# A change to a kernel

A Trainium2 kernel in raw Bass. Each change is traced through the code before it is run; then its result is given, and at the end why.

## The inputs

From the reference program:

~~~python
kernel_name = 'mk_prb_d2_jaxref_r8_8b8ce5'
~~~

The reference program's inputs, by name, type and shape:

~~~text
L0_attn_x: float32 [8, 512, 128]
L0_attn_w_qkv: float32 [384, 128]
L0_attn_b_qkv: float32 [384]
L0_attn_w_out: float32 [128, 128]
L0_attn_b_out: float32 [128]
L0_ffn_Ws1: float32 [128, 64]
L0_ffn_Ws2: float32 [64, 128]
L0_ffn_W1: float32 [8, 128, 64]
L0_ffn_W2: float32 [8, 64, 128]
L0_ffn_Wr: float32 [128, 8]
L1_attn_w_in: float32 [384, 128]
L1_attn_w_out: float32 [128, 128]
L1_attn_beta: float32 [16, 11]
L1_ffn_gamma_light: float32 [128]
L1_ffn_wq_light: float32 [128, 512]
L1_ffn_wkv_light: float32 [128, 1024]
L1_ffn_wo_light: float32 [512, 128]
L1_ffn_q_routing_token: float32 [128]
L1_ffn_kv_routing_token: float32 [128]
L1_ffn_gamma_heavy: float32 [128]
L1_ffn_wq_heavy: float32 [128, 512]
L1_ffn_wkv_heavy: float32 [1024, 128]
L1_ffn_wo_heavy: float32 [512, 128]
~~~

## The kernel

This version passes the check below. Parts that the changes do not touch are left out, as marked.

~~~python
import math
from contextlib import ExitStack
import concourse.bass as bass
from concourse import mybir
from concourse.alu_op_type import AluOpType as ALU
ACT = mybir.ActivationFunctionType
F32 = mybir.dt.float32
BF16 = mybir.dt.bfloat16
I32 = mybir.dt.int32
AX = mybir.AxisListType
P = 128
B, S, D = 8, 512, 128
T = S // P
H0, HD0 = 16, 8
NEG = -1e30
# ... lines 16 to 21 left out
class Chain:
    def __init__(self, eng, sem, turn=0, per=0):
        self.eng, self.sem, self.base, self.per, self.n = eng, sem, turn * per, per, 0
    def __call__(self, ins, held=None):
        self.n += 1
        ins.then_inc(self.sem, 1)
        self.eng.wait_ge(self.sem, self.base + self.n)
# ... lines 29 to 36 left out
    for _ in range(2):
# ... lines 38 to 40 left out
class Mem:
    def __init__(self, nc, ctx, phase=""):
        self.nc, self.ctx, self.phase, self.sems = nc, ctx, phase, []
    def sb(self, name, shape, dt=F32):
        return self.ctx.enter_context(self.nc.sbuf_tensor(self.phase + name, shape, dt))
    def sem(self, name):
        sem = self.ctx.enter_context(self.nc.semaphore(self.phase + name))
        self.sems.append(sem.num)
        return sem
LATE_LOADS = 11
BETA_FACTOR = (1.0, 1.0, 1.0, 4.0, 1.0, 4.0, 1.0, 4.0, 1.0, 8.0, 2.0)
# ... lines 52 to 175 stand in the diff
    return max(value, 1) if isinstance(value, int) else value
def pipelined(eng, turn, plan):
    for i in range(-2, B):
        turn(i, plan(i >= 0, -1 <= i < B - 1, i < B - 2, i), i % 2)
MAX_UNITS = [(3, (h,)) for h in range(4)] + [(2, (h,)) for h in range(4)] + [(1, (0, 1)), (1, (2, 3)), (0, (0, 1, 2, 3))]
GROUPS = H0 // 4
N_MAX = GROUPS * len(MAX_UNITS)
EXP_UNITS = ([[(h, 0, 0)] for h in range(4)] + [[(h, 1, 0), (h, 3, 3 * P)] for h in range(4)]
             + [[(h, 2, 0), (h + 1, 2, 2 * P)] for h in (0, 2)])
N_GRP = len(EXP_UNITS)
N_EXP = GROUPS * N_GRP
SLOTS = 3
PT_SLOTS = 8
QUAD_ENDS = (3, 7, 9)
QUADS = len(QUAD_ENDS)
N_PV = GROUPS * QUADS
# ... lines 192 to 201 stand in the diff
        return 1 if idx[0] < N_MAX // 2 else 0
    if name in ("parts", "minus_max"):
        return 1 if idx[0] < GROUPS // 2 else 0
    return AHEAD[name]
def l0_plan(p2, p1, front, i=None):
# ... lines 207 to 212 stand in the diff
    step = (end - first) / N_MAX
    for half, wanted in ((1, p2), (0, p1)):
        for k in range(N_MAX // 2) if wanted else ():
            put(first + (k + (1 - half) * N_MAX // 2) * step, "max", half * N_MAX // 2 + k)
# ... lines 217 to 228 left out
    if p2:
        first, end = L0_AT["scores"]
# ... lines 231 to 239 left out
def layer0(nc, g, w):
    with ExitStack() as ctx:
        m = Mem(nc, ctx, "l0_")
        ps = g.ps
# ... lines 244 to 251 left out
        qS, kS = g.qS, g.kS
# ... lines 253 to 260 left out
        mpart_full = m.sb("mpart", [P, T, P], BF16)
        mpart = mpart_full[:, :, 0:12].rearrange("p t (c h) -> p t c h", c=3)
        mT = m.sb("mT", [12, S], BF16)
        PT = m.sb("PT", [P, PT_SLOTS, S])
# ... lines 265 to 268 left out
        (xn_made, turned, xnT_made, qk_proj, full_made, rest_made, second_made, split, stored, laid, laid_late,
         v_proj, v_made, h_proj, relu, squared, l_proj, l_made, scored, maxed, m_made, m_turned, mT_made, mlaid,
         st_made, exped, pv_done, OT_made, OT_turned, o_made, o_turned, oT_made, acc_made, x_made, x_bias, xnT_kept) = loop_sems = tuple(
            m.sem(n) for n in (
# ... lines 273 to 275 left out
        rows_set, rows_laid, v_set, m_clear, bq_made, dch_pre, dch_post, held = (
            m.sem(n) for n in "rows_set rows_laid v_set m_clear bq_made dch_pre dch_post held".split())
        BANK_M, BANK_S, BANK_O = 7, 2, 5
        BANKS_MAX = (0, 1, 6)
        by_feature = nc.dram_tensor("by_feature", [2, 3, P, S], BF16).ap()
        LOADS = 2 * len(Q_PART) + 1
# ... lines 282 to 302 stand in the diff
                        sp.wait_ge(split, upto(b, 2, n + 1))
                        sp.wait_ge(laid, upto(b, 16 * LOADS, 0))
                        sp.wait_ge(laid_late, upto(b, 16 * LOADS, 0))
                        sp.dma_start(by_feature[n].rearrange("c p s -> p c s"), part[:, n, :, :]).then_inc(stored, 16)
                    elif name == "lay_out":
# ... lines 308 to 311 left out
                        sp.dma_start(qS[a][ROW_MAX:ROW_MAX + 3, half, :], none[:].to_broadcast([3, H0 // 2, S])).then_inc(landed, 16)
                        for rows, side, parts in ((qS[a], 0, Q_PART), (kS[a], 1, K_PART)):
                            for r, c in enumerate(parts):
                                sp.dma_start(rows[HD0 * r:HD0 * r + HD0, half, :],
                                             by_feature[side, c].rearrange("(h d) s -> d h s", d=HD0)[:, half, :]).then_inc(landed, 16)
            pipelined(sp, turn, l0_plan)
# ... lines 318 to 335 stand in the diff
                    n = idx[0] if idx else 0
                    if name == "hidden":
                        pool.wait_ge(relu, upto(b, 1, 1))
                        pool.wait_ge(acc_made, upto(b - 1, 1, 0))
                        pool.tensor_tensor(h2[1 - a][:], hr[:], hr[:], ALU.mult).then_inc(squared, 1)
# ... lines 341 to 345 left out
                    elif name == "turn":
                        pool.wait_ge(xnT_made, upto(b, 1, 1))
                        pool.sem_inc(held, 1)
                        pool.tensor_copy(g.xnT_all[:, bass.ds(b * S, S)], xnT[:]).then_inc(xnT_kept, 1)
# ... lines 350 to 356 stand in the diff
                    name, *idx = [step for step in l0_plan(i > 0, i >= 0, i < B - 1) if step[0] in EMPTIED][-1]
                    before.append((name, i - 1 + ahead(name, idx), idx[0] if idx else 0))
                for name, *idx in plan:
                    b = i + ahead(name, idx)
                    n = idx[0] if idx else 0
                    if name in EMPTIED:
                        for last, of, k in before:
                            sem, per = EMPTIED[last]
                            pe.wait_ge(sem, upto(of, per, k + 1))
                        before = [(name, b, n)]
                    if name == "turn":
                        pe.wait_ge(xn_made, upto(b, 1, 1))
# ... lines 369 to 376 stand in the diff
                            ins = pe.matmul(ps[:, BANK_M, t * P:(t + 1) * P], lhsT=xnT[:, t * P:(t + 1) * P], rhs=g.wt[:, 2, :],
# ... lines 378 to 383 stand in the diff
                            ins = pe.matmul(ps[:, BANK_M, t * 8:(t + 1) * 8], lhsT=xnT[:, t * P:(t + 1) * P], rhs=g.wr[:],
                                            start=True, stop=True)
                        ins.then_inc(l_proj, 1)
                    elif name == "max":
# ... lines 388 to 393 stand in the diff
                        if n == N_MAX // 2:
                            pe.wait_ge(laid_late, upto(b, 16 * LOADS, 16 * LOADS))
                        pe.wait_ge(maxed, upto(b, N_MAX, n - 2))
                        bank = BANKS_MAX[(b * N_MAX + n) % 3]
                        q, k = qS[b % 2], kS[b % 2]
# ... lines 399 to 425 left out
                    elif name == "weigh":
                        grp, quad = divmod(n, QUADS)
# ... lines 428 to 433 left out
                        first = grp * N_GRP + (QUAD_ENDS[quad - 1] + 1 if quad else 0)
                        parts = [(kt, hh, u, c) for u in range(first, end + 1) for hh, kt, c in EXP_UNITS[u % N_GRP]]
# ... lines 436 to 449 left out
                    elif name == "out_project":
                        pe.wait_ge(oT_made, upto(b, 1, 1))
                        pe.wait_ge(squared, upto(b, 1, 1))
                        for t in range(T):
                            out = ps[:, BANK_M, t * P:(t + 1) * P]
                            pe.matmul(out, lhsT=oT[:, t * P:(t + 1) * P], rhs=g.wt[:, 3, :], start=True, stop=False)
                            ins = pe.matmul(out, lhsT=h2[a][:, t * P:(t + 1) * P], rhs=g.ws2[:], start=False, stop=True)
                        ins.then_inc(acc_made, 1)
# ... lines 458 to 463 stand in the diff
                for name, *idx in plan:
                    b = i + ahead(name, idx)
                    n = idx[0] if idx else 0
                    if name == "turn":
                        act.wait_ge(turned, upto(b, 1, 1))
                        act.wait_ge(l_proj, upto(b, 1, 0))
                        act.wait_ge(xnT_kept, upto(b, 1, 0))
                        act.copy(xnT[:], ps[:, BANK_M, :]).then_inc(xnT_made, 1)
# ... lines 472 to 478 left out
                    elif name == "split" and idx[1] == 0:
                        act.wait_ge(rest_made, upto(b, 2, n + 1))
                        act.copy(part[:, n, 1, :], rest[:]).then_inc(second_made, 1)
# ... lines 482 to 485 left out
                    elif name == "minus_max":
                        act.wait_ge(m_turned, upto(b, GROUPS, n + 1))
                        act.wait_ge(mlaid, upto(b, 16 * GROUPS, 16 * n))
                        act.copy(mT[:], ps[:, BANK_M, :].bitcast(BF16)[0:12, 0:S]).then_inc(mT_made, 1)
                    elif name == "scores":
                        act.wait_ge(st_made, upto(b, N_EXP, n + 1))
                        act.wait_ge(pv_done, upto(b, N_PV, quad_of(n - PT_SLOTS) + 1))
                        act.activation(PT[:, n % PT_SLOTS, :], ps[:, BANK_S + n % SLOTS, :], ACT.Exp).then_inc(exped, 1)
                    elif name == "weigh" and n % QUADS == QUADS - 1:
# ... lines 495 to 497 left out
                        act.copy(OT[:], ps[:, BANK_O, :]).then_inc(OT_made, 1)
                    elif name == "out_turn":
                        act.wait_ge(o_turned, upto(b, 1, 1))
                        act.wait_ge(acc_made, upto(b, 1, 0))
                        act.copy(oT[:], ps[:, BANK_M, :]).then_inc(oT_made, 1)
# ... lines 503 to 508 stand in the diff
                for name, *idx in plan:
# ... lines 510 to 517 stand in the diff
                        for t in range(T):
# ... lines 519 to 524 stand in the diff
                        dve.wait_ge(turned, upto(b, 1, 0))
                        for t in range(T):
                            ins = dve.tensor_scalar(xn[:, t, :], g.xs[:, bass.ds(b * T + t, 1), :], mv[:, t, 0:1],
                                                    rstd[:, 1, t:t + 1], ALU.subtract, ALU.mult)
                        ins.then_inc(xn_made, 1)
                    elif name == "split" and idx[1] == 0:
                        dve.wait_ge(full_made, upto(b, 2, n + 1))
                        dve.wait_ge(split, upto(b, 2, n))
                        dve.tensor_tensor(rest[:], full[:], part[:, n, 0, :], ALU.subtract).then_inc(rest_made, 1)
                    elif name == "split":
# ... lines 535 to 541 stand in the diff
                            ins = dve.tensor_tensor(va[1 - a][:, t, :, 0:HD0],
                                                    ps[:, BANK_M, t * P:(t + 1) * P].rearrange("p (h d) -> p h d", h=H0),
                                                    g.bv[:].rearrange("p (h d) -> p h d", h=H0), ALU.add)
                        ins.then_inc(v_made, 1)
                    elif name == "logits":
# ... lines 547 to 549 left out
                    elif name == "max":
                        grp, u = divmod(n, len(MAX_UNITS))
                        qt, heads = MAX_UNITS[u]
# ... lines 553 to 575 left out
                    elif name == "out_project":
                        dve.wait_ge(acc_made, upto(b, 1, 1))
                        dve.wait_ge(x_bias, upto(b, 1, 1))
                        x_b = g.xs[:, bass.ds(b * T, T), :]
                        dve.tensor_tensor(x_b, ps[:, BANK_M, :].rearrange("p (t d) -> p t d", t=T), x_b,
# ... lines 581 to 586 stand in the diff
        m = Mem(nc, ctx, "gt_")
        top = m.sb("top8", [P, N, 8])
        d = m.sb("gate_d", [P, 4, N])
        total = m.sb("gate_total", [P, 1])
        topped, exped, dch, counted, summed, flagged = (m.sem(n) for n in "topped exped dch counted summed flagged".split())
        block = ctx.enter_context(nc.Block())
        @block.vector
        def _(dve):
            link = Chain(dve, dch)
            for t in range(N):
                ins = dve.max(top[:, t, :], g.logits[:, t, :])
            link(ins)
            dve.tensor_tensor(d[:, 0, :], top[:, :, 1], top[:, :, 0], ALU.subtract).then_inc(topped, 1)
            dve.wait_ge(exped, 1)
            link(dve.tensor_scalar(d[:, 2, :], d[:, 1, :], 1.0, None, ALU.add))
            link(dve.reciprocal(d[:, 3, :], d[:, 2, :]))
            link(dve.tensor_scalar(d[:, 3, :], d[:, 3, :], 1.0, None, ALU.is_ge))
            link(dve.tensor_tensor(g.gate[:], g.logits[:], top[:, :, 0:1].to_broadcast([P, N, 8]), ALU.is_equal))
            link(dve.tensor_tensor(g.gate[:], g.gate[:],
                                   d[:, 3, :].rearrange("p (n a) -> p n a", a=1).to_broadcast([P, N, 8]), ALU.mult))
            dve.tensor_reduce(total[:], g.gate[:], AX.XY, ALU.add).then_inc(counted, 1)
            dve.wait_ge(summed, 1)
            dve.tensor_copy(g.any_gate[:], g.ps[:, 0, 0:1]).then_inc(flagged, 1)
            dve.wait_ge(flagged, 1)
        @block.scalar
        def _(act):
            act.wait_ge(topped, 1)
            act.activation(d[:, 1, :], d[:, 0, :], ACT.Exp).then_inc(exped, 1)
        @block.sync
        def _(sp):
            sp.wait_ge(g.late_loaded, 16 * LATE_LOADS)
        @block.gpsimd
        def _(pool):
            pool.sem_clear(g.spent_sems)
        @block.tensor
        def _(pe):
            pe.wait_ge(counted, 1)
            pe.matmul(g.ps[:, 0, 0:1], lhsT=g.ones[:], rhs=total[:], start=True, stop=True).then_inc(summed, 1)
def routed_experts(nc, g):
    with ExitStack() as ctx:
        m = Mem(nc, ctx, "ex_")
        ps = g.ps
# ... lines 629 to 636 left out
        block = ctx.enter_context(nc.Block())
        @block.sync
        def _(sp):
            for turns in (added, g_turned, gated, squared, y_made):
                sp.sem_inc(turns, 1)
        @block.gpsimd
        def _(pool):
            with pool.If(pool.value_load(g.any_gate[0:1, 0:1]) > 0):
                pool.memset(esel[:], 1.0).then_inc(e_set, 1)
                pool.wait_ge(e_set, 1)
                pool.affine_select(out=esel[:], in_=esel[:], compare_op=ALU.is_equal, fill=0.0, base=0,
                                   pattern=[[-2, 4], [-1, 2], [0, 64]], channel_multiplier=1).then_inc(e_set, 1)
        @block.tensor
        def _(pe):
            with pe.If(pe.value_load(g.any_gate[0:1, 0:1]) > 0):
                pe.wait_ge(e_set, 2)
                with pe.Fori(0, B) as i:
                    pe.wait_ge(gate_copied, i + 1)
                    for t in range(T):
                        ins = pe.transpose(ps[0:8, 0, t * P:(t + 1) * P], gate[:, t, :], g.ident[:])
                    ins.then_inc(g_turned, 1)
                    pe.wait_ge(gT_made, i + 1)
                    for c in range(4):
                        pe.wait_ge(squared, i * 4 + c + 1)
                        pe.matmul(ps[:, 1 + c % 2, :], lhsT=g.w1[:, 2 * c:2 * c + 2, :],
                                  rhs=g.xnT_all[:, bass.ds(i * S, S)], start=True, stop=True).then_inc(h_made, 1)
                        pe.wait_ge(gated, i * 4 + c + 1)
                        pe.matmul(ps[:, 3 + c % 2, :], lhsT=esel[:, c, :, :], rhs=gT[:], start=True,
                                  stop=True).then_inc(spread, 1)
                    pe.wait_ge(gated, i * 4 + 4 + 1)
                    pe.wait_ge(added, i + 1)
                    for t in range(T):
                        for c in range(4):
                            ins = pe.matmul(ps[:, 5, t * P:(t + 1) * P], lhsT=r2[:, c, t * P:(t + 1) * P], rhs=g.w2[:, c, :],
                                            start=c == 0, stop=c == 3)
                    ins.then_inc(y_made, 1)
        @block.scalar
        def _(act):
            with act.If(act.value_load(g.any_gate[0:1, 0:1]) > 0):
                with act.Fori(0, B) as i:
                    act.wait_ge(g_turned, i + 2)
                    act.copy(gT[:], ps[0:8, 0, :]).then_inc(gT_made, 1)
                    for c in range(4):
                        act.wait_ge(h_made, i * 4 + c + 1)
                        act.wait_ge(gated, i * 4 + 1)
                        act.activation(r[:, c, :], ps[:, 1 + c % 2, :], ACT.Relu).then_inc(relu_made, 1)
        @block.vector
        def _(dve):
            with dve.If(dve.value_load(g.any_gate[0:1, 0:1]) > 0):
                with dve.Fori(0, B) as i:
                    dve.wait_ge(g_turned, i + 1)
                    dve.tensor_copy(gate[:], g.gate[:, bass.ds(i * T, T), :]).then_inc(gate_copied, 1)
                    dve.wait_ge(y_made, i + 1)
                    for c in range(4):
                        dve.wait_ge(relu_made, i * 4 + c + 1)
                        dve.tensor_tensor(r2[:, c, :], r[:, c, :], r[:, c, :], ALU.mult).then_inc(squared, 1)
                        dve.wait_ge(spread, i * 4 + c + 1)
                        dve.wait_ge(squared, i * 4 + c + 2)
                        dve.tensor_tensor(r2[:, c, :], r2[:, c, :], ps[:, 3 + c % 2, :], ALU.mult).then_inc(gated, 1)
                    dve.wait_ge(y_made, i + 2)
                    x_b = g.xs[:, bass.ds(i * T, T), :]
                    dve.tensor_tensor(x_b, ps[:, 5, :].rearrange("p (t d) -> p t d", t=T), x_b, ALU.add).then_inc(added, 1)
                dve.wait_ge(added, B + 1)
KEEP = (256, 128)
# ... lines 701 to 705 left out
ROUTES = 2 * B
# ... lines 707 to 709 left out
PICKED = {B - 4: 9, B - 3: 9, B - 2: 10, B - 1: PICKS - 28}
CUT_TURNS = B - 4
def routing_slots(i):
# ... lines 713 to 722 left out
    else:
        first = sum(count for turn, count in PICKED.items() if turn < i)
# ... lines 725 to 778 left out
def layer1(nc, g):
    HL, HDL = 8, 64
    with ExitStack() as ctx:
        m = Mem(nc, ctx, "l1_")
        ps = g.ps
# ... lines 784 to 804 left out
        PT = m.sb("PT", [P, 2, S])
# ... lines 806 to 818 left out
        var, rstd, norm, fine, tmp = (ob[:, 2, k * B * T:(k + 1) * B * T] for k in range(5))
# ... lines 820 to 846 left out
        DONE = {"turn_xn": xn_turned, "turn_xr": xr_turned, "cheb_k": k_proj, "cheb_q": q_proj, "cheb_v": v_proj,
                "local_q": lq_proj, "local_k": lk_proj, "local_v": lv_proj, "sum_keys": kv_prod, "cheb_out": c_out,
                "cheb_project": c_proj}
        EMPTIED = {"turn_xn": (xnT_made, 1), "turn_xr": (xlT_made, 1), "cheb_k": (raw_made, 2), "cheb_q": (raw_made, 2),
# ... lines 851 to 864 left out
        block = ctx.enter_context(nc.Block())
# ... lines 866 to 876 left out
        def _(sp):
            for sem in loop_sems:
                sp.sem_inc(sem, PRIME)
            for b in range(B):
                sp.wait_ge(s_out, b + 1)
                sp.dma_start(g.s_dram[:, b, :], s_rows[b]).then_inc(s_stored, 16)
            def turn(i, plan, a):
                for name, n in plan:
                    if name == "fetch":
                        sp.wait_ge(s_stored, 16 * B)
                        sp.dma_start(s[:], g.s_dram.rearrange("r b (e n) -> (r b e) n", e=8)).then_inc(s_loaded, 16)
                    elif name == "score":
                        sp.wait_ge(score_made, 1)
                        sp.dma_start(g.sc_dram.rearrange("r (e n) -> (r e) n", e=8), E[:]).then_inc(score_out, 16)
                        sp.wait_ge(score_out, 16)
                        sp.dma_start(sc[:], g.sc_dram).then_inc(score_in, 16)
            pipelined(sp, turn, l1_plan)
        @block.gpsimd
        def _(pool):
            pool.memset(tk[:, 0, :, :], 1.0).then_inc(ones_set, 1)
            pool.memset(tq[:, 0, :], 1.0).then_inc(ones_set, 1)
            for a in range(2):
                pool.memset(lv[a][:], 1.0).then_inc(ones_set, 1)
            pool.memset(minus[:], -ROOT2).then_inc(ones_set, 1)
# ... lines 901 to 1144 left out
        def _(dve):
# ... lines 1146 to 1173 left out
            def turn(i, plan, a):
                nxt = 1 - a
                link = chains.setdefault(i < 0, Chain(dve, dch_pre if i < 0 else dch_post))
                for name, n in plan:
# ... lines 1178 to 1322 left out
                    elif name == "pick":
# ... lines 1324 to 1326 left out
                        rows = slice(0, ROUTES) if n < KEEP[1] // 8 else slice(0, B)
# ... lines 1328 to 1353 left out
def heavy(nc, g, out):
    HL, HDL = 8, 64
    NK, NQ = KEEP
    KT = NK // P
    with ExitStack() as ctx:
        m = Mem(nc, ctx, "hv_")
        ps = g.ps
# ... lines 1361 to 1370 left out
        PT = m.sb("PT", [P, 2, KT, S])
# ... lines 1372 to 1384 left out
        DONE = {"gather": (gathered, xg_made, 1), "turn_xg": (xg_turned, xgT_made, 1), "turn_pick": (pick_turned, pickT_made, 1),
                "kept_q": (q_proj, q_made, 1), "kept_k": (k_proj, k_made, 2), "kept_v": (v_proj, v_made, 2),
                "scatter": (scattered, x_made, 1)}
        block = ctx.enter_context(nc.Block())
# ... lines 1389 to 1391 left out
        def _(sp):
            for sem in loop_sems:
                sp.sem_inc(sem, PRIME)
            def turn(i, plan, a):
                for name, n in plan:
                    b = batch_of(i, name)
                    if name == "scatter":
                        sp.wait_ge(x_made, upto(b, 1, 1))
                        sp.dma_start(out[bass.ds(b, 1)].rearrange("b (t p) d -> p (b t) d", p=P),
                                     g.xs[:, bass.ds(b * T, T), :]).then_inc(stored, 16)
            pipelined(sp, turn, heavy_plan)
            sp.wait_ge(stored, 16 * B)
        @block.gpsimd
        def _(pool):
            for a in range(2):
                pool.memset(v[a][:], 1.0).then_inc(ones_set, 1)
        @block.tensor
        def _(pe):
            def turn(i, plan, a):
                last = {} if i < 0 else {BANK["scatter", 0]: ("scatter", 0, i - 1)}
                for name, n in plan:
                    b = batch_of(i, name)
                    if name in DONE:
                        bank = BANK[name, n]
                        if bank in last:
                            of, k_last, b_last = last[bank]
                            _, emptied, per = DONE[of]
# ... lines 1419 to 1439 left out
                    elif name == "kept_k":
                        for c in range(2):
                            first = (2 * n + c) * P
# ... lines 1443 to 1453 left out
                    if name == "scores":
# ... lines 1455 to 1458 left out
                        rows = slice(64 * n, 64 * n + 64)
# ... lines 1460 to 1495 left out
        def _(act):
            def turn(i, plan, a):
                nxt = 1 - a
                for name, n in plan:
                    b = batch_of(i, name)
                    if name in ("gather", "turn_xg", "kept_q", "kept_k"):
                        done, _, per = DONE[name]
# ... lines 1503 to 1532 left out
        def _(dve):
            dve.wait_ge(ones_set, 2)
            chains = {}
            def turn(i, plan, a):
# ... lines 1537 to 1585 left out
class Shared:
    def __init__(self, nc, ctx):
        m = Mem(nc, ctx)
        self.ps = ctx.enter_context(nc.psum_tensor("ps", [P, 8, 512], F32))
        self.xs = m.sb("xs", [P, B * T, P])
        self.ident = m.sb("ident", [P, P])
        self.identb = m.sb("identb", [P, P], BF16)
        self.maskb = m.sb("maskb", [P, 2, P], BF16)
        self.ones = m.sb("ones", [P, P])
        self.blk = m.sb("blk", [P, P])
        self.iota = m.sb("iota", [P, 256])
        self.mbeta = m.sb("mbeta", [P, 11, 32])
        self.wt = m.sb("wt", [P, 7, P])
        self.wout4 = m.sb("wout4", [P, 4, P])
        self.wkh, self.wvh = m.sb("wkh", [P, 512]), m.sb("wvh", [P, 512])
        self.ws1, self.ws2, self.wr = m.sb("ws1", [P, P]), m.sb("ws2", [P, P]), m.sb("wr", [P, 8])
        self.w1, self.w2 = m.sb("w1", [P, 8, 64]), m.sb("w2", [P, 4, P])
        self.bqkv, self.bv, self.bo = m.sb("bqkv", [P, 3]), m.sb("bv", [P, P]), m.sb("bo", [P, P])
        self.gl, self.gh, self.tok = m.sb("gl", [P, 1]), m.sb("gh", [P, 1]), m.sb("tok", [P, 2])
        self.wql, self.wkvl, self.wol = m.sb("wql", [P, 512]), m.sb("wkvl", [P, 1024]), m.sb("wol", [P, 4, P])
        self.wqh, self.woh = m.sb("wqh", [P, 512]), m.sb("woh", [P, 4, P])
        self.logits = m.sb("logits", [P, B * T, 8])
# ... lines 1608 to 1610 left out
        self.spent_sems = range(0)
        self.x_loaded, self.late_loaded = m.sem("x_loaded"), m.sem("late_loaded")
# ... lines 1613 to 1617 left out
def build(nc, w, out):
    with ExitStack() as ctx:
        g = Shared(nc, ctx)
        with ExitStack() as first:
# ... lines 1622 to 1628 stand in the diff
        layer1(nc, g)
        heavy(nc, g, out)
_INS = ['L0_attn_x', 'L0_attn_w_qkv', 'L0_attn_b_qkv', 'L0_attn_w_out', 'L0_attn_b_out', 'L0_ffn_Ws1', 'L0_ffn_Ws2',
        'L0_ffn_W1', 'L0_ffn_W2', 'L0_ffn_Wr', 'L1_attn_w_in', 'L1_attn_w_out', 'L1_attn_beta', 'L1_ffn_gamma_light',
        'L1_ffn_wq_light', 'L1_ffn_wkv_light', 'L1_ffn_wo_light', 'L1_ffn_q_routing_token',
# ... lines 1634 to 1648 left out
~~~

## The check

Each version is built for the chip and then run in the instruction-level simulator with its race detector on. The run must end, and the outputs must be finite and agree with the reference within bounds. A version can fail by a data race, a semaphore race, a deadlock, NaN or inf, wrong values, a read of memory that it has not written, or a refusal by the build. The simulator fills memory that was never written with NaN and refuses most reads of bytes that still belong to an earlier tile.

## Change 1, to the kernel above

~~~diff
--- before.py
+++ after.py
@@ -52,124 +52,6 @@
 ROOT2 = 2.0 ** 0.5
 SQUARES = ((2, 1, ROOT2, 0.0), (4, 2, ROOT2, -ROOT2), (6, 3, 2.0 * ROOT2, 0.0), (8, 4, ROOT2, -ROOT2))
 PRODUCTS = ((3, 2, -1.5, 1), (5, 2, -1.0, 3), (7, 4, -1.0, 3), (9, 6, -1.0, 3), (10, 4, -1.0, 6))
-def setup(nc, g, w):
-    with ExitStack() as ctx:
-        m = Mem(nc, ctx)
-        nat = m.sb("nat", [P, 16, P])
-        loaded, w_loaded, ident_made, ident_b, turned, moved, made, beta_ld, mb, rows_clear, rep_made, padded = (m.sem(n) for n in (
-            "loaded", "w_loaded", "ident_made", "ident_b", "turned", "moved", "made", "beta_ld", "mb", "rows_clear", "rep_made", "padded"))
-        g.spent_sems = range(min(m.sems), max(m.sems) + 1)
-        rep = m.sb("rep", [P, 4, 4, 32])
-        betac = m.sb("betac", [P, 11])
-        blk4 = m.sb("blk4", [P, 32])
-        block = ctx.enter_context(nc.Block())
-        ps = g.ps
-        @block.sync
-        def _(sp):
-            with nc.allow_non_contiguous_dma(reason="columns of small vectors"):
-                sp.dma_start(nat[:, 0:3, :], w["L0_attn_w_qkv"].rearrange("(c p) d -> p c d", p=P)).then_inc(w_loaded, 16)
-                sp.dma_start(nat[:, 3, :], w["L0_attn_w_out"]).then_inc(w_loaded, 16)
-                sp.dma_start(nat[:, 4:7, :], w["L1_attn_w_in"].rearrange("(c p) d -> p c d", p=P)).then_inc(w_loaded, 16)
-                sp.dma_start(nat[:, 7, :], w["L1_attn_w_out"]).then_inc(w_loaded, 16)
-                sp.dma_start(nat[:, 8:16, :], w["L1_ffn_wkv_heavy"].rearrange("(c p) d -> p c d", p=P)).then_inc(w_loaded, 16)
-                n = 0
-                x = w["L0_attn_x"].rearrange("b (t p) d -> p (b t) d", p=P)
-                for dst, src in (
-                    (g.xs[:, 0:2 * T, :], x[:, 0:2 * T, :]),
-                    (g.ws1[:, 0:64], w["L0_ffn_Ws1"]), (g.ws2[0:64, :], w["L0_ffn_Ws2"]), (g.wr[:], w["L0_ffn_Wr"]),
-                    (g.bqkv[:], w["L0_attn_b_qkv"].rearrange("(c p) -> p c", p=P)),
-                    (g.bv[:], w["L0_attn_b_qkv"][2 * P:3 * P].rearrange("(a d) -> a d", a=1).to_broadcast([P, P])),
-                    (g.bo[:], w["L0_attn_b_out"].rearrange("(a d) -> a d", a=1).to_broadcast([P, P])),
-                ):
-                    sp.dma_start(dst, src).then_inc(loaded, 16)
-                    n += 1
-                sp.dma_start(betac[:], w["L1_attn_beta"].rearrange("h (a m) -> h a m", a=1)
-                             .to_broadcast([H0, HD0, 11])).then_inc(beta_ld, 16)
-            sp.wait_ge(loaded, 16 * n)
-        @block.scalar
-        def _(act):
-            with nc.allow_non_contiguous_dma(reason="columns of small vectors"):
-                x = w["L0_attn_x"].rearrange("b (t p) d -> p (b t) d", p=P)
-                act.dma_start(g.xs[:, 2 * T:B * T, :], x[:, 2 * T:B * T, :]).then_inc(g.x_loaded, 16)
-                for dst, src in (
-                    (g.w1[:], w["L0_ffn_W1"].rearrange("e d f -> d e f")),
-                    (g.w2[:], w["L0_ffn_W2"].rearrange("(c e) f d -> (e f) c d", e=2)),
-                    (g.gl[:], w["L1_ffn_gamma_light"].rearrange("(p a) -> p a", a=1)),
-                    (g.gh[:], w["L1_ffn_gamma_heavy"].rearrange("(p a) -> p a", a=1)),
-                    (g.tok[:, 0:1], w["L1_ffn_kv_routing_token"].rearrange("(p a) -> p a", a=1)),
-                    (g.tok[:, 1:2], w["L1_ffn_q_routing_token"].rearrange("(p a) -> p a", a=1)),
-                    (g.wql[:], w["L1_ffn_wq_light"]), (g.wkvl[:], w["L1_ffn_wkv_light"]),
-                    (g.wol[:], w["L1_ffn_wo_light"].rearrange("(c p) d -> p c d", p=P)),
-                    (g.wqh[:], w["L1_ffn_wq_heavy"]),
-                    (g.woh[:], w["L1_ffn_wo_heavy"].rearrange("(c p) d -> p c d", p=P)),
-                ):
-                    act.dma_start(dst, src).then_inc(g.late_loaded, 16)
-        @block.gpsimd
-        def _(pool):
-            pool.memset(g.ident[:], 1.0).then_inc(made, 1)
-            pool.memset(g.maskb[:], 0.0).then_inc(made, 1)
-            pool.memset(g.ones[:], 1.0).then_inc(made, 1)
-            pool.memset(g.blk[:], 1.0).then_inc(made, 1)
-            pool.wait_ge(made, 4)
-            pool.affine_select(out=g.ident[:], in_=g.ident[:], compare_op=ALU.is_equal, fill=0.0, base=0,
-                               pattern=[[-1, P]], channel_multiplier=1).then_inc(ident_made, 1)
-            pool.affine_select(out=g.maskb[:, 0, :], in_=g.maskb[:, 0, :], compare_op=ALU.is_ge, fill=NEG, base=0,
-                               pattern=[[-1, P]], channel_multiplier=1).then_inc(made, 1)
-            pool.affine_select(out=g.maskb[:, 1, :], in_=g.maskb[:, 1, :], compare_op=ALU.is_ge, fill=NEG, base=0,
-                               pattern=[[1, P]], channel_multiplier=-1).then_inc(made, 1)
-            pool.affine_select(out=g.blk[:], in_=g.blk[:], compare_op=ALU.is_ge, fill=0.0, base=0,
-                               pattern=[[-HD0, H0], [0, HD0]], channel_multiplier=1).then_inc(made, 1)
-            pool.wait_ge(made, 7)
-            pool.affine_select(out=g.blk[:], in_=g.blk[:], compare_op=ALU.is_ge, fill=0.0, base=HD0 - 1,
-                               pattern=[[HD0, H0], [0, HD0]], channel_multiplier=-1).then_inc(made, 1)
-            pool.iota(g.iota[:], pattern=[[1, 256]], base=0, channel_multiplier=0,
-                      allow_small_or_imprecise_dtypes=True).then_inc(made, 1)
-            pool.wait_ge(ident_made, 1)
-            pool.tensor_copy(g.identb[:], g.ident[:]).then_inc(ident_b, 1)
-            for rows in (g.kS[1], g.qS[1]):
-                pool.memset(rows[:].bitcast(F32), 0.0).then_inc(rows_clear, 1)
-            pool.memset(g.ws1[:, 64:P], 0.0).then_inc(padded, 1)
-            pool.wait_ge(padded, 1)
-            pool.memset(g.ws2[64:P, :], 0.0).then_inc(padded, 1)
-            pool.wait_ge(padded, 2)
-            pool.wait_ge(made, 9)
-            pool.wait_ge(ident_b, 1)
-            pool.wait_ge(rows_clear, 4)
-        @block.tensor
-        def _(pe):
-            pe.wait_ge(ident_made, 1)
-            pe.wait_ge(w_loaded, 80)
-            for c in [*range(7), *range(8, 16)]:
-                pe.transpose(ps[:, c // 4, (c % 4) * P:(c % 4 + 1) * P], nat[:, c, :], g.ident[:])
-            pe.wait_ge(rep_made, 1)
-            for r in range(4):
-                ins = pe.transpose(ps[:, 4, r * P:(r + 1) * P], rep[:, r, :, :], g.ident[:])
-            ins.then_inc(turned, 1)
-        @block.vector
-        def _(dve):
-            for rows in (g.qS[0], g.kS[0]):
-                dve.memset(rows[:].bitcast(F32), 0.0).then_inc(rows_clear, 1)
-            dve.wait_ge(w_loaded, 80)
-            dve.tensor_copy(rep[:], nat[:, 7, :].rearrange("p (r a d) -> p r a d", r=4, a=1).to_broadcast([P, 4, 4, 32])).then_inc(rep_made, 1)
-            dve.wait_ge(turned, 1)
-            dve.tensor_copy(g.wt[:, 0:4, :], ps[:, 0, :]).then_inc(moved, 1)
-            dve.tensor_copy(g.wt[:, 4:7, :], ps[:, 1, 0:3 * P]).then_inc(moved, 1)
-            dve.tensor_copy(g.wout4[:], ps[:, 4, :].rearrange("p (r d) -> p r d", r=4)).then_inc(moved, 1)
-            for c in (0, 1):
-                heads = ps[:, 2 + c, :].rearrange("p (h k d) -> p h k d", h=4, k=2)
-                for k, dst in ((0, g.wkh), (1, g.wvh)):
-                    dve.tensor_copy(dst[:, c * 256:c * 256 + 256].rearrange("p (h d) -> p h d", h=4),
-                                    heads[:, :, k, :]).then_inc(moved, 1)
-            dve.wait_ge(made, 9)
-            dve.wait_ge(beta_ld, 16)
-            for first in range(0, P, 32):
-                quad = slice(first, first + 32)
-                dve.tensor_copy(blk4[quad, :], g.blk[quad, quad]).then_inc(mb, 1)
-            dve.wait_ge(mb, 4)
-            for k in range(11):
-                dve.tensor_scalar(g.mbeta[:, k, :], blk4[:], betac[:, k:k + 1], BETA_FACTOR[k], ALU.mult, ALU.mult).then_inc(mb, 1)
-            dve.wait_ge(mb, 15)
-            dve.wait_ge(moved, 7)
 PRIME = 3
 def upto(b, per, n):
     value = b * per + n + PRIME
@@ -192,10 +74,10 @@
 def quad_of(u):
     grp, u = divmod(u, N_GRP)
     return grp * QUADS + next(q for q, end in enumerate(QUAD_ENDS) if u <= end)
-L0_AT = {"v": 1, "hidden": 3, "logits": 4.8, "max": (2.5, 46), "parts": 0.3, "minus_max": 2.92, "norm": (0.5, 2.5, 3.5, 4.6), "turn": 8.9,
+L0_AT = {"later_weights": 24, "v": 1, "hidden": 3, "logits": 4.8, "max": (2.5, 46), "parts": 0.3, "minus_max": 2.92, "norm": (0.5, 2.5, 3.5, 4.6), "turn": 8.9,
          "lay_out": (26, 40.8), "project": (11.01, 18.9), "split": (1.54, 5), "weigh": 2.01, "scores": (-0.2, 40.5), "turn_out": 3.3,
          "out_turn": 46.1, "out_project": 48}
-AHEAD = {"v": 1, "hidden": 1, "logits": 1, "norm": 2, "turn": 2, "project": 2, "split": 2, "lay_out": 2,
+AHEAD = {"later_weights": 0, "later_loads": 0, "v": 1, "hidden": 1, "logits": 1, "norm": 2, "turn": 2, "project": 2, "split": 2, "lay_out": 2,
          "scores": 0, "weigh": 0, "turn_out": 0, "out_turn": 0, "out_project": 0}
 def ahead(name, idx):
     if name == "max":
@@ -207,6 +89,10 @@
     at = {}
     def put(u, *step):
         at.setdefault(u, []).append(step)
+    if p1 and not p2:
+        put(L0_AT["later_weights"], "later_weights")
+    if i == 0:
+        put(0, "later_loads")
     if p1:
         put(L0_AT["v"], "v"), put(L0_AT["hidden"], "hidden"), put(L0_AT["logits"], "logits")
     first, end = L0_AT["max"]
@@ -282,21 +168,65 @@
         EMPTIED = {"v": (v_made, 1), "hidden": (relu, 1), "logits": (l_made, 1), "minus_max": (mT_made, GROUPS),
                    "turn": (xnT_made, 1), "project": (full_made, 2), "turn_out": (o_made, GROUPS),
                    "out_turn": (oT_made, 1), "out_project": (x_made, 1)}
-        g.spent_sems = range(g.spent_sems.start, max(m.sems) + 1)
+        betac = m.sb("betac", [P, 11])
+        blk4 = m.sb("blk4", [P, 32])
+        nat = PT[:, 0:4, :].rearrange("p a (c d) -> p (a c) d", d=P)
+        rep = PT[:, 4, :].rearrange("p (r a d) -> p r a d", r=4, a=4)
+        (x0_loaded, x1_loaded, wqkv_loaded, first_loaded, w_loaded, beta_ld, ident_made, ident_b, made, rows_clear, later_rows_clear, padded,
+         wqkv_turned, wqkv_made, rep_made, w_turned, moved, mb) = (m.sem(n) for n in (
+             "x0_loaded x1_loaded wqkv_loaded first_loaded w_loaded beta_ld ident_made ident_b made rows_clear later_rows_clear padded "
+             "wqkv_turned wqkv_made rep_made w_turned moved mb").split())
+        FIRST_LOADS = 7
+        g.spent_sems = range(min(m.sems), max(m.sems) + 1)
         block = ctx.enter_context(nc.Block())
         @block.sync
         def _(sp):
+            x = w["L0_attn_x"].rearrange("b (t p) d -> p (b t) d", p=P)
+            sp.dma_start(g.xs[:, 0:T, :], x[:, 0:T, :]).then_inc(x0_loaded, 16)
+            sp.dma_start(nat[:, 0:3, :], w["L0_attn_w_qkv"].rearrange("(c p) d -> p c d", p=P)).then_inc(wqkv_loaded, 16)
             for sem in loop_sems:
                 sp.sem_inc(sem, PRIME)
+            with nc.allow_non_contiguous_dma(reason="columns of small vectors"):
+                for dst, src in (
+                    (g.bqkv[:], w["L0_attn_b_qkv"].rearrange("(c p) -> p c", p=P)),
+                    (g.bv[:], w["L0_attn_b_qkv"][2 * P:3 * P].rearrange("(a d) -> a d", a=1).to_broadcast([P, P])),
+                    (g.bo[:], w["L0_attn_b_out"].rearrange("(a d) -> a d", a=1).to_broadcast([P, P])),
+                    (g.ws1[:, 0:64], w["L0_ffn_Ws1"]), (g.ws2[0:64, :], w["L0_ffn_Ws2"]), (g.wr[:], w["L0_ffn_Wr"]),
+                    (nat[:, 3, :], w["L0_attn_w_out"]),
+                ):
+                    sp.dma_start(dst, src).then_inc(first_loaded, 16)
+                sp.dma_start(g.xs[:, T:2 * T, :], x[:, T:2 * T, :]).then_inc(x1_loaded, 16)
+                sp.dma_start(betac[:], w["L1_attn_beta"].rearrange("h (a m) -> h a m", a=1)
+                             .to_broadcast([H0, HD0, 11])).then_inc(beta_ld, 16)
+            sp.dma_start(nat[:, 4:7, :], w["L1_attn_w_in"].rearrange("(c p) d -> p c d", p=P)).then_inc(w_loaded, 16)
+            sp.dma_start(nat[:, 7, :], w["L1_attn_w_out"]).then_inc(w_loaded, 16)
+            sp.dma_start(nat[:, 8:16, :], w["L1_ffn_wkv_heavy"].rearrange("(c p) d -> p c d", p=P)).then_inc(w_loaded, 16)
+            sp.dma_start(g.xs[:, 2 * T:B * T, :], x[:, 2 * T:B * T, :]).then_inc(g.x_loaded, 16)
             sp.wait_ge(rows_set, 4)
             for a in range(2):
+                sp.wait_ge((rows_clear, later_rows_clear)[a], 2)
                 for rows, r, kind in [(kS[a], ROW_POS, 0), (qS[a], ROW_POS, 1)] + [(kS[a], ROW_MAX + c, 2) for c in range(3)]:
                     sp.dma_start(rows[r:r + 1, :, :], fixed[:, kind:kind + 1, :].to_broadcast([1, H0, S])).then_inc(rows_laid, 16)
             def turn(i, plan, a):
                 for name, *idx in plan:
                     b = i + ahead(name, idx)
                     n = idx[0] if idx else 0
-                    if name == "minus_max":
+                    if name == "later_loads":
+                        with nc.allow_non_contiguous_dma(reason="columns of small vectors"):
+                            for dst, src in (
+                                (g.w1[:], w["L0_ffn_W1"].rearrange("e d f -> d e f")),
+                                (g.w2[:], w["L0_ffn_W2"].rearrange("(c e) f d -> (e f) c d", e=2)),
+                                (g.gl[:], w["L1_ffn_gamma_light"].rearrange("(p a) -> p a", a=1)),
+                                (g.gh[:], w["L1_ffn_gamma_heavy"].rearrange("(p a) -> p a", a=1)),
+                                (g.tok[:, 0:1], w["L1_ffn_kv_routing_token"].rearrange("(p a) -> p a", a=1)),
+                                (g.tok[:, 1:2], w["L1_ffn_q_routing_token"].rearrange("(p a) -> p a", a=1)),
+                                (g.wql[:], w["L1_ffn_wq_light"]), (g.wkvl[:], w["L1_ffn_wkv_light"]),
+                                (g.wol[:], w["L1_ffn_wo_light"].rearrange("(c p) d -> p c d", p=P)),
+                                (g.wqh[:], w["L1_ffn_wq_heavy"]),
+                                (g.woh[:], w["L1_ffn_wo_heavy"].rearrange("(c p) d -> p c d", p=P)),
+                            ):
+                                sp.dma_start(dst, src).then_inc(g.late_loaded, 16)
+                    elif name == "minus_max":
                         sp.wait_ge(mT_made, upto(b, GROUPS, n + 1))
                         sp.dma_start(qS[b % 2][ROW_MAX:ROW_MAX + 3, 4 * n:4 * n + 4, :], mT[:]).then_inc(mlaid, 16)
                     elif name == "split" and idx[1] == 1:
@@ -318,18 +248,45 @@
             sp.wait_ge(mlaid, upto(B, 16 * GROUPS, 0))
         @block.gpsimd
         def _(pool):
+            pool.memset(g.ident[:], 1.0).then_inc(made, 1)
+            pool.memset(g.maskb[:], 0.0).then_inc(made, 1)
+            pool.memset(g.ones[:], 1.0).then_inc(made, 1)
+            pool.memset(g.blk[:], 1.0).then_inc(made, 1)
+            pool.wait_ge(made, 4)
+            pool.affine_select(out=g.ident[:], in_=g.ident[:], compare_op=ALU.is_equal, fill=0.0, base=0,
+                               pattern=[[-1, P]], channel_multiplier=1).then_inc(ident_made, 1)
             pool.iota(fixed[:, 0, :], pattern=[[1, S]], base=-S // 2, channel_multiplier=0,
                       allow_small_or_imprecise_dtypes=True).then_inc(rows_set, 1)
             pool.memset(fixed[:, 1, :], 1.0).then_inc(rows_set, 1)
             pool.memset(fixed[:, 2, :], -1.0).then_inc(rows_set, 1)
             pool.memset(none[:], 0.0).then_inc(rows_set, 1)
-            pool.memset(mpart_full[:].bitcast(F32), 0.0).then_inc(m_clear, 1)
-            pool.wait_ge(m_clear, 1)
+            pool.memset(kS[0][:].bitcast(F32), 0.0).then_inc(rows_clear, 1)
             for a in range(2):
                 pool.memset(va[a][:, :, :, HD0:32], 0.0).then_inc(v_set, 1)
+            pool.memset(mpart_full[:].bitcast(F32), 0.0).then_inc(m_clear, 1)
+            pool.memset(g.ws1[:, 64:P], 0.0).then_inc(padded, 1)
+            pool.wait_ge(padded, 1)
+            pool.memset(g.ws2[64:P, :], 0.0).then_inc(padded, 1)
+            pool.wait_ge(padded, 2)
             pool.wait_ge(v_set, 2)
             for a in range(2):
                 pool.memset(va[a][:, :, :, HD0:HD0 + 1], 1.0).then_inc(v_set, 1)
+            pool.affine_select(out=g.maskb[:, 0, :], in_=g.maskb[:, 0, :], compare_op=ALU.is_ge, fill=NEG, base=0,
+                               pattern=[[-1, P]], channel_multiplier=1).then_inc(made, 1)
+            pool.affine_select(out=g.maskb[:, 1, :], in_=g.maskb[:, 1, :], compare_op=ALU.is_ge, fill=NEG, base=0,
+                               pattern=[[1, P]], channel_multiplier=-1).then_inc(made, 1)
+            pool.affine_select(out=g.blk[:], in_=g.blk[:], compare_op=ALU.is_ge, fill=0.0, base=0,
+                               pattern=[[-HD0, H0], [0, HD0]], channel_multiplier=1).then_inc(made, 1)
+            pool.wait_ge(made, 7)
+            pool.affine_select(out=g.blk[:], in_=g.blk[:], compare_op=ALU.is_ge, fill=0.0, base=HD0 - 1,
+                               pattern=[[HD0, H0], [0, HD0]], channel_multiplier=-1).then_inc(made, 1)
+            pool.iota(g.iota[:], pattern=[[1, 256]], base=0, channel_multiplier=0,
+                      allow_small_or_imprecise_dtypes=True).then_inc(made, 1)
+            pool.wait_ge(ident_made, 1)
+            pool.tensor_copy(g.identb[:], g.ident[:]).then_inc(ident_b, 1)
+            for rows in (kS[1], qS[1]):
+                pool.memset(rows[:].bitcast(F32), 0.0).then_inc(later_rows_clear, 1)
+            pool.wait_ge(first_loaded, 16 * FIRST_LOADS)
             def turn(i, plan, a):
                 for name, *idx in plan:
                     b = i + ahead(name, idx)
@@ -350,7 +307,11 @@
             pipelined(pool, turn, l0_plan)
         @block.tensor
         def _(pe):
-            pe.wait_ge(v_set, 4)
+            pe.wait_ge(ident_made, 1)
+            pe.wait_ge(wqkv_loaded, 16)
+            for c in range(3):
+                ins = pe.transpose(ps[:, 0, c * P:(c + 1) * P], nat[:, c, :], g.ident[:])
+            ins.then_inc(wqkv_turned, 1)
             def turn(i, plan, a):
                 before = []
                 if i > -2:
@@ -369,8 +330,19 @@
                         for t in range(T):
                             ins = pe.transpose(ps[:, BANK_M, t * P:(t + 1) * P], xn[:, t, :], g.ident[:])
                         ins.then_inc(turned, 1)
+                    elif name == "later_weights":
+                        pe.wait_ge(wqkv_made, 1)
+                        pe.wait_ge(w_loaded, 48)
+                        for c in [3, 4, 5, 6, *range(8, 16)]:
+                            pe.transpose(ps[:, c // 4, (c % 4) * P:(c % 4 + 1) * P], nat[:, c, :], g.ident[:])
+                        pe.wait_ge(rep_made, 1)
+                        for r in range(4):
+                            ins = pe.transpose(ps[:, 4, r * P:(r + 1) * P], rep[:, r, :, :], g.ident[:])
+                        ins.then_inc(w_turned, 1)
                     elif name == "project":
                         pe.wait_ge(xnT_made, upto(b, 1, 1))
+                        if b == 0 and n == 0:
+                            pe.wait_ge(wqkv_made, 1)
                         pe.matmul(ps[:, BANK_M, :], lhsT=g.wt[:, n, :], rhs=xnT[:], start=True, stop=True).then_inc(qk_proj, 1)
                     elif name == "v":
                         for t in range(T):
@@ -378,6 +350,9 @@
                                             start=True, stop=True)
                         ins.then_inc(v_proj, 1)
                     elif name == "hidden":
+                        if b == 0:
+                            pe.wait_ge(first_loaded, 16 * FIRST_LOADS)
+                            pe.wait_ge(padded, 2)
                         pe.matmul(ps[:, BANK_M, :], lhsT=g.ws1[:], rhs=xnT[:], start=True, stop=True).then_inc(h_proj, 1)
                     elif name == "logits":
                         for t in range(T):
@@ -388,6 +363,10 @@
                         grp, u = divmod(n, len(MAX_UNITS))
                         qt, heads = MAX_UNITS[u]
                         N = (qt + 1) * P
+                        if b == 0 and n == 0:
+                            pe.wait_ge(moved, 7)
+                            pe.wait_ge(made, 9)
+                            pe.wait_ge(ident_b, 1)
                         if n == 0:
                             pe.wait_ge(rows_laid, 16 * 10)
                             pe.wait_ge(laid, upto(b, 16 * LOADS, 16 * LOADS))
@@ -458,6 +437,9 @@
             pipelined(pe, turn, l0_plan)
         @block.scalar
         def _(act):
+            act.wait_ge(wqkv_turned, 1)
+            act.copy(g.wt[:, 0:3, :], ps[:, 0, 0:3 * P]).then_inc(wqkv_made, 1)
+            act.wait_ge(first_loaded, 16 * FIRST_LOADS)
             act.mul(bq[:], g.bqkv[:, 0:1], HD0 ** -0.5).then_inc(bq_made, 1)
             act.wait_ge(bq_made, 1)
             def turn(i, plan, a):
@@ -503,6 +485,7 @@
             pipelined(act, turn, l0_plan)
         @block.vector
         def _(dve):
+            dve.memset(qS[0][:].bitcast(F32), 0.0).then_inc(rows_clear, 1)
             chains = {}
             def turn(i, plan, a):
                 link = chains.setdefault(i < 0, Chain(dve, dch_pre if i < 0 else dch_post))
@@ -510,8 +493,8 @@
                     b = i + ahead(name, idx)
                     n = idx[0] if idx else 0
                     if name == "norm" and n == 0:
-                        if b == 2:
-                            dve.wait_ge(g.x_loaded, 16)
+                        if b < 3:
+                            dve.wait_ge((x0_loaded, x1_loaded, g.x_loaded)[b], 16)
                         for t in range(T):
                             ins = dve.bn_stats(st[:, t, :], g.xs[:, bass.ds(b * T + t, 1), :])
                         link(ins, held)
@@ -519,6 +502,27 @@
                             ins = dve.bn_aggr(mv[:, t, :], st[:, t, :])
                         link(ins)
                         link(dve.tensor_scalar(rstd[:, 0, :], mv[:, :, 1], EPS, None, ALU.add))
+                    elif name == "later_weights":
+                        dve.wait_ge(w_loaded, 48)
+                        dve.tensor_copy(rep[:], nat[:, 7, :].rearrange("p (r a d) -> p r a d", r=4, a=1)
+                                        .to_broadcast([P, 4, 4, 32])).then_inc(rep_made, 1)
+                        dve.wait_ge(w_turned, 1)
+                        dve.tensor_copy(g.wt[:, 3, :], ps[:, 0, 3 * P:4 * P]).then_inc(moved, 1)
+                        dve.tensor_copy(g.wt[:, 4:7, :], ps[:, 1, 0:3 * P]).then_inc(moved, 1)
+                        dve.tensor_copy(g.wout4[:], ps[:, 4, :].rearrange("p (r d) -> p r d", r=4)).then_inc(moved, 1)
+                        for c in (0, 1):
+                            heads = ps[:, 2 + c, :].rearrange("p (h k d) -> p h k d", h=4, k=2)
+                            for k, dst in ((0, g.wkh), (1, g.wvh)):
+                                dve.tensor_copy(dst[:, c * 256:c * 256 + 256].rearrange("p (h d) -> p h d", h=4),
+                                                heads[:, :, k, :]).then_inc(moved, 1)
+                        dve.wait_ge(made, 9)
+                        dve.wait_ge(beta_ld, 16)
+                        for first in range(0, P, 32):
+                            quad = slice(first, first + 32)
+                            dve.tensor_copy(blk4[quad, :], g.blk[quad, quad]).then_inc(mb, 1)
+                        dve.wait_ge(mb, 4)
+                        for k in range(11):
+                            dve.tensor_scalar(g.mbeta[:, k, :], blk4[:], betac[:, k:k + 1], BETA_FACTOR[k], ALU.mult, ALU.mult).then_inc(mb, 1)
                     elif name == "norm" and n < 3:
                         inv_sqrt(dve, link, rstd[:, 0, :], rstd[:, 1, :], rstd[:, 2, :], n - 1)
                     elif name == "norm":
@@ -535,7 +539,9 @@
                         dve.wait_ge(second_made, upto(b, 2, n + 1))
                         dve.tensor_tensor(part[:, n, 2, :], rest[:], part[:, n, 1, :], ALU.subtract).then_inc(split, 1)
                     elif name == "v":
-                        dve.wait_ge(v_set, 4)
+                        if b == 0:
+                            dve.wait_ge(v_set, 4)
+                            dve.wait_ge(first_loaded, 16 * FIRST_LOADS)
                         dve.wait_ge(v_proj, upto(b, 1, 1))
                         dve.wait_ge(pv_done, upto(b - 1, N_PV, 0))
                         for t in range(T):
@@ -581,6 +587,7 @@
                                           ALU.add).then_inc(x_made, 1)
             pipelined(dve, turn, l0_plan)
             dve.wait_ge(x_made, upto(B, 1, 0))
+            dve.wait_ge(mb, 15)
 def gates(nc, g):
     N = B * T
     with ExitStack() as ctx:
@@ -1622,7 +1629,6 @@
             rows = Mem(nc, first, "l0_")
             g.qS = [rows.sb(f"qS{a}", [P, H0, S], BF16) for a in range(2)]
             g.kS = [rows.sb(f"kS{a}", [P, H0, S], BF16) for a in range(2)]
-            setup(nc, g, w)
             layer0(nc, g, w)
         gates(nc, g)
         routed_experts(nc, g)
~~~

### Trace

1. The diff, in order.
   - `setup` goes. With it go its own `nat`, `rep`, 12 semaphores and block, plus the end waits (`loaded`, `padded`, `made`, `ident_b`, `rows_clear`, `moved`, `mb`).
   - The plan tables gain `later_weights` (at 24) and `later_loads` (at 0).
   - `layer0` gains `betac`, `blk4`, views `nat` = `PT[:, 0:4, :]` and `rep` = `PT[:, 4, :]`, 18 semaphores and a new `spent_sems`.
   - SP issues the first loads, waits on clears per `a`, and issues 11 late loads.
   - Pool makes the constants, and its `m_clear` wait goes.
   - PE puts the QKV transposes in bank 0, gains `later_weights` (banks 0 to 4) and new first-use waits, and loses `v_set`.
   - ACT copies `wt[:, 0:3]`.
   - DVE clears `qS[0]`, waits for x per batch, gains `later_weights` and ends on `mb` 15.
   - `build` drops the call to `setup`.

2. Plan. `pipelined` passes p2 = `i >= 0` and p1 = `-1 <= i < B - 1`. `if p1 and not p2` therefore holds only at i = -1, so `later_weights` occurs once. `if i == 0` gives one `later_loads`. PE's reconstruction of the previous plan omits `i`, so it makes no `later_loads`. It also keeps only names in `EMPTIED`, and neither new name is there. Both names are in `AHEAD`, so `ahead` finds them.

3. Does any `max` touch banks 0, 1 or 6 before the weights use bank 0 or 1? N_MAX = 44 and step = 43.5/44 = 0.989. In turn -1 only half 0 is present, starting at 2.5 + 22·0.989 = 24.25, later than 24. On PE `max` n = 0 of b = 0 also waits `moved` 7. DVE makes one copy to `wt[3]`, one to `wt[4:7]`, one to `wout4` and four to `wkh`/`wvh`: seven. Closed by `pe.wait_ge(moved, 7)`.

4. Bank 0 between the engines. PE transposes c = 0..2 and increments `wqkv_turned`. ACT waits for it, reads bank 0 and increments `wqkv_made`. PE waits `wqkv_made` before transpose c = 3 writes bank 0. DVE reads banks 0 to 4 after `w_turned`. Meanwhile PE's next work is in bank 7 (`BANK_M`) or is `max`, which waits. Score banks 2 to 4 and bank 5 need p2, so turn 0. There is no bank overlap.

5. Shapes of the views. `PT` is [128, 8, 512] fp32. Slots 0 to 3 hold 2048 elements = 16·128, and the merge (a c) has steps 512 and 128, uniform since c = 4. `rep` takes 512 = 4·4·32. `nat` and `rep` do not overlap.

6. Is `PT` overwritten while still used as `nat` or `rep`? The first writer is ACT in `scores` of turn 0, after `st_made` from PE. PE by then passed its transposes, `rep_made` (DVE's read of `nat[:, 7, :]`) and `w_turned`. Loads are covered too: `wqkv_loaded` 16, `w_loaded` 48 = three DMAs, and `nat[:, 3, :]` by `first_loaded` 112, which PE waits for in `hidden` of b = 0 at position 3 of the same turn, before 24. Closed.

7. `first_loaded` counts bqkv, bv, bo, ws1, ws2, wr and nat 3: seven, so 112 is the full total. Only the full total is waited for, which is what the Trainium skill's DMA page demands, since intermediate values say nothing about which bytes landed. ACT waits before `bq`, DVE before `g.bv`, Pool before its turns (`g.bo`), and PE before `ws1`, `wr` and `ws2`. `v` on PE at position 1 needs only `g.wt[:, 2, :]`, covered by `wqkv_made` at `project` of b = 0 in turn -2.

8. x slices. `norm` runs two ahead: b = 0 in turn -2, 1 in turn -1, 2 in turn 0. DVE waits `(x0_loaded, x1_loaded, g.x_loaded)[b]`. The slices 0:T, T:2T and 2T:8T cover everything, and b = 3..7 follow b = 2 on DVE. Pool's later write of `x_bias` is in left-out lines; in the old kernel too, the late x slices were only observed by DVE, but the precise chain cannot be seen.

9. Constants on Pool. `made`: four memsets (4), two mask selects and one blk select (7), then blk and iota (9). The in-place selects wait 4 and 7. `ident` has its own `ident_made`, which PE waits for first. `identb` is written after Pool's `ident_made` wait, and PE waits `ident_b` before `max`. DVE waits `made` 9 before reading `g.blk`.

10. Removed Pool wait: `m_clear` now has an increment and no printed waiter. Can DVE write `mpart` under the memset? Pool issues the `mpart_full` memset before the two `va` one-column memsets, and DVE waits `v_set` 4 at `v` of b = 0, position 1 of turn -1, before any `max`. Is a later Pool completion proof of the earlier one? The Trainium skill's GPSIMD page says core k starts N+1 only after finishing its share of N, and that completion needs all eight cores. So completion of the later memset implies the earlier one has landed. Its warning concerns a next Pool instruction reading another core's partitions, which is absent. Pool also waits `padded` 2 after that memset. Closed by `dve.wait_ge(v_set, 4)`.

11. PE lost `v_set` 4. It now waits `made` 9 at the first `max`, incremented by Pool after the `va` memsets, well before `weigh` in turn 0. Closed.

12. Row clears. `rows_clear` reaches 2 from Pool (`kS[0]`) and DVE (`qS[0]`); `later_rows_clear` reaches 2 from Pool. SP waits for each pair before the five DMAs of that `a`, and PE waits `rows_laid` 160 = 10 DMAs. The only targets compared are full totals, so differing increment order cannot satisfy a wait early. The `padded` columns of `ws1` (64:128) and rows of `ws2` (64:128) are disjoint from the DMAs, and PE waits 2.

13. Deadlock. Pool's prologue waits only on itself until `first_loaded`. SP issues those loads before its own waits. DVE's memset waits on nothing. PE and ACT meet once on `wqkv_*`; PE needs only `ident_made` and a DMA for it. In `later_weights` PE waits `rep_made`, which DVE produces after `w_loaded`; DVE's earlier steps in that turn depend on PE steps placed before 24. No cycle appears.

14. Ends. The late loads are 11 entries, equal to `LATE_LOADS`, and gates waits 176. DVE ends with `mb` 15 = 4 + 11. `spent_sems` spans all of `m.sems`, now including the 18 created before it; `x_loaded` and `late_loaded` belong to `Shared`, outside it. Each new DMA semaphore is waited for at its full total before the block ends. `betac` and `blk4` add 172 bytes per partition before padding, a small growth.

15. Operand legality. The new ACT form is `act.copy(g.wt[:, 0:3, :], ps[:, 0, 0:3 * P])`: a [128, 3, 128] output from a [128, 384] input, 384 elements each, fp32, PSUM read and SBUF write, both allowed to ScalarE. DVE's copies pair the same two forms. Whether the builder accepts the unequal ranks on `copy` is not printed; a small residual risk.

16. Weighing. No certain fault was found. The riskiest new access is DVE's write of `mpart` without the `m_clear` wait, closed by `dve.wait_ge(v_set, 4)`. Next is the reuse of `PT`, closed by `rep_made`, `w_turned` and `st_made`. The forecast is a pass, with residual doubt on the ACT copy's ranks and left-out lines.

Verdict before the run: it passes the check (chance of passing: 80 in 100).

### Result

The version passed the check. It also gave the right result on a Trainium2 chip.

## Why change 1 passed

A near version failed with a semaphore race:

~~~text
SemaphoreRace: Pool (I-547) increments semaphore 155:l0_rows_clear from 2 to 3 and is not ordered after SP (I-105)'s wait for it >= 2, which can be met by DVE (I-5782) (incremented it to 1) and also by this update: on hardware the wait may pass after either.
~~~

From that version to this one:

~~~diff
--- before.py
+++ after.py
@@ -173,7 +173,7 @@
         nat = PT[:, 0:4, :].rearrange("p a (c d) -> p (a c) d", d=P)
         rep = PT[:, 4, :].rearrange("p (r a d) -> p r a d", r=4, a=4)
-        (x0_loaded, x1_loaded, wqkv_loaded, first_loaded, w_loaded, beta_ld, ident_made, ident_b, made, rows_clear, padded,
+        (x0_loaded, x1_loaded, wqkv_loaded, first_loaded, w_loaded, beta_ld, ident_made, ident_b, made, rows_clear, later_rows_clear, padded,
          wqkv_turned, wqkv_made, rep_made, w_turned, moved, mb) = (m.sem(n) for n in (
-             "x0_loaded x1_loaded wqkv_loaded first_loaded w_loaded beta_ld ident_made ident_b made rows_clear padded "
+             "x0_loaded x1_loaded wqkv_loaded first_loaded w_loaded beta_ld ident_made ident_b made rows_clear later_rows_clear padded "
              "wqkv_turned wqkv_made rep_made w_turned moved mb").split())
         FIRST_LOADS = 7
@@ -205,5 +205,5 @@
             sp.wait_ge(rows_set, 4)
             for a in range(2):
-                sp.wait_ge(rows_clear, 2 * a + 2)
+                sp.wait_ge((rows_clear, later_rows_clear)[a], 2)
                 for rows, r, kind in [(kS[a], ROW_POS, 0), (qS[a], ROW_POS, 1)] + [(kS[a], ROW_MAX + c, 2) for c in range(3)]:
                     sp.dma_start(rows[r:r + 1, :, :], fixed[:, kind:kind + 1, :].to_broadcast([1, H0, S])).then_inc(rows_laid, 16)
@@ -286,5 +286,5 @@
             pool.tensor_copy(g.identb[:], g.ident[:]).then_inc(ident_b, 1)
             for rows in (kS[1], qS[1]):
-                pool.memset(rows[:].bitcast(F32), 0.0).then_inc(rows_clear, 1)
+                pool.memset(rows[:].bitcast(F32), 0.0).then_inc(later_rows_clear, 1)
             pool.wait_ge(first_loaded, 16 * FIRST_LOADS)
             def turn(i, plan, a):
~~~

The fragile place is SP's gate on the row clears. `qS[0]` is cleared by DVE, while `kS[0]`, `kS[1]` and `qS[1]` are cleared by Pool, and nothing orders DVE's memset against Pool's later two. This version counts the `a = 0` pair on `rows_clear` and the `a = 1` pair on `later_rows_clear`. So `sp.wait_ge((rows_clear, later_rows_clear)[a], 2)` always needs every increment its semaphore gets in this phase.

The near version used `rows_clear` for all four, with `sp.wait_ge(rows_clear, 2 * a + 2)`. Two of Pool's three increments could then meet the first wait while DVE's memset of `qS[0]` was still running. The message shows this: Pool (I-547) raises `l0_rows_clear` from 2 to 3, unordered after SP (I-105)'s wait for 2, which DVE (I-5782) or that update can meet. Likely harm (not run on a chip): SP lays the `ROW_POS` row in `qS[0]` and the late memset zeroes it.

The deciding rule comes from the message: an increment that could meet a wait in place of another engine's unordered increment must be ordered after the wait or after the increments that the wait counted. The removed `setup` also shared `rows_clear` across both engines, but its only printed wait was for the full total, `pool.wait_ge(rows_clear, 4)`, with no printed partial wait.

The trace in hindsight. Step 12 decided it: each pair has its own semaphore, and SP waits for the whole count of 2, so order among the increments cannot matter. It closed in one line the place where the near version failed, though step 16 ranked `mpart` and `PT` as riskier. Recounted: 18 new semaphores, seven `moved` copies, 112 for `first_loaded`, 176 for the late loads, 172 bytes, 4 + 11 for `mb`, all agree. Steps 7 (Pool's `g.bo`), 8 (the `x_bias` chain) and 13 (DVE's earlier steps) rested partly on left-out lines. The result settles step 15's doubt, since the build took the `act.copy` ranks, and step 13's, since the run ended.

To carry over. When a change adds a wait for part of a count on a semaphore that two unordered engines increment, check whether the later increments of one engine can stand in for the missing one of the other; a separate semaphore per waited group, waited for at its full total, closes it.
